# A change to a kernel

A Trainium2 kernel in raw Bass. Each change is traced through the code before it is run; then its result is given, and at the end why.

## The inputs

From the reference program:

~~~python
kernel_name = 'mk_decoder_postln_d2_seqx_r4_9d2732'
~~~

The reference program's inputs, by name, type and shape:

~~~text
x: float32 [4, 512, 256]
ctx_512: float32 [4, 1601, 128]
L0_attn_in_proj_weight: float32 [768, 256]
L0_attn_in_proj_bias: float32 [768]
L0_attn_out_proj_weight: float32 [256, 256]
L0_attn_out_proj_bias: float32 [256]
L0_xattn_Wq: float32 [256, 256]
L0_xattn_bq: float32 [256]
L0_xattn_Wk: float32 [128, 256]
L0_xattn_bk: float32 [256]
L0_xattn_Wv: float32 [128, 256]
L0_xattn_bv: float32 [256]
L0_ffn_w_router: float32 [16, 256]
L0_ffn_gate_up_proj: float32 [16, 256, 1024]
L0_ffn_down_proj: float32 [16, 512, 256]
L0_ffn_w_gate: float32 [512, 256]
L0_ffn_w_up: float32 [512, 256]
L0_ffn_w_down: float32 [256, 512]
L1_attn_wq_w: float32 [256, 256]
L1_attn_wq_b: float32 [256]
L1_attn_wk_w: float32 [256, 256]
L1_attn_wk_b: float32 [256]
L1_attn_wv_w: float32 [256, 256]
L1_attn_wv_b: float32 [256]
L1_attn_wo_w: float32 [256, 256]
L1_attn_wo_b: float32 [256]
L1_xattn_Wq: float32 [256, 256]
L1_xattn_bq: float32 [256]
L1_xattn_Wk: float32 [128, 256]
L1_xattn_bk: float32 [256]
L1_xattn_Wv: float32 [128, 256]
L1_xattn_bv: float32 [256]
L1_xattn_Wo: float32 [256, 256]
L1_xattn_bo: float32 [256]
L1_ffn_Wq: float32 [256, 256]
L1_ffn_routers: float32 [255, 256]
L1_ffn_leaf_keys: float32 [256, 256]
L1_ffn_leaf_values: float32 [256, 256]
L1_ffn_Wout_w: float32 [256, 256]
L1_ffn_Wout_b: float32 [256]
~~~

## The kernel

This version passes the check below. Parts that the changes do not touch are left out, as marked.

~~~python
from contextlib import ExitStack
import numpy as np
import concourse.bass as bass
from concourse import mybir
F32 = mybir.dt.float32
BF16 = mybir.dt.bfloat16
I32 = mybir.dt.int32
ALU = mybir.AluOpType
ACT = mybir.ActivationFunctionType
AX = mybir.AxisListType.X
P = 128
B, L, D = 4, 512, 256
N = B * L
T = N // P
TB = L // P
KD = D // P
H, HD = 16, 16
CTX, CD = 1601, 128
CT = -(-CTX // P)
E, F = 16, 512
FC = F // P
BANK = 512
EPS = 1e-5
SCALE = HD ** -0.5
G = 4
# ... lines 26 to 40 left out
def ctx_rows(kt):
    return min(P, CTX - kt * P)
class Env:
    pass
class Tail:
    def __init__(self, env, c, name, banks, tiles, kc, behind=0, inputs=True, copied=False):
        self.env, self.tiles, self.kc, self.banks, self.behind = env, tiles, kc, banks, behind
        self.tc = tc = len(tiles(0))
        self.ring = ring = TB // tc
        self.shared = banks[0] == banks[2]
        sb, sem = env.alloc(c)
        self.cT = sb(name + "_cT", [P, ring, KD, tc * P], F32) if inputs else None
        self.r = sb(name + "_r", [P, ring, tc, D], F32)
        self.st = sb(name + "_st", [P, ring, tc, 6], F32)
        self.mv = sb(name + "_mv", [P, ring, tc, 2], F32)
        self.ve = sb(name + "_ve", [P, ring, tc], F32)
        self.rstd = sb(name + "_rstd", [P, ring, tc], F32)
        self.s_cT_ps = sem(name + "_cT_ps")
        self.s_cT = sem(name + "_cT")
        self.s_proj = sem(name + "_proj")
        self.s_pr = sem(name + "_pr") if copied else None
        self.s_xb = sem(name + "_xb")
        self.s_r = sem(name + "_r")
        self.s_st = sem(name + "_st")
        self.s_mv = sem(name + "_mv")
        self.s_ve = sem(name + "_ve")
        self.s_rstd = sem(name + "_rstd")
        self.s_xn = sem(name + "_xn")
        self.s_xT_ps = sem(name + "_xT_ps")
        self.s_xT = sem(name + "_xT")
    def ps(self, which, c):
        width = 2 * BANK // self.ring
        at = self.banks[which] * BANK + c % self.ring * width
        return self.env.PS[:, at:at + width]
# ... lines 75 to 82 left out
    def turn(self, pe, ps, i, src):
        for k in range(KD):
            at = (k * self.tc + i) * P
            last = pe.transpose(ps[:, at:at + P], src[:, k * P:(k + 1) * P], self.env.ident)
        return last
    def pe_in(self, pe, c, nat, ready):
# ... lines 89 to 91 left out
        for i in range(self.tc):
            ready(i)
            last = self.turn(pe, self.ps(0, c), i, nat(i))
        last.then_inc(self.s_cT_ps, 1)
    def act_in(self, act, c):
        act.wait_ge(self.s_cT_ps, c + 1)
        self.free(act, self.s_proj, c)
        act.activation(self.cT[:, c % self.ring, :, :].rearrange("p k n -> p (k n)"), self.ps(0, c),
                       ACT.Copy).then_inc(self.s_cT, 1)
    def pe_proj(self, pe, c, w, lhs=None):
# ... lines 102 to 105 left out
        for i in range(self.tc):
            for k in range(self.kc):
                last = pe.matmul(self.ps(1, c)[:, i * D:(i + 1) * D], lhs(i, k), w(k),
                                 start=(k == 0), stop=(k == self.kc - 1))
        last.then_inc(self.s_proj, 1)
    def act_proj(self, act, c):
        act.wait_ge(self.s_proj, c + 1)
        self.free(act, self.s_xn, c)
        act.activation(self.r[:, c % self.ring, :, :].rearrange("p t n -> p (t n)"), self.ps(1, c),
                       ACT.Copy).then_inc(self.s_pr, 1)
# ... lines 116 to 123 left out
    def dve_sum(self, dve, c, biased=True):
# ... lines 125 to 128 left out
        dve.tensor_tensor(self.r[:, c % self.ring, :, :], self.ps(1, c).rearrange("p (t n) -> p t n", t=self.tc),
# ... lines 130 to 145 left out
    def dve_apply(self, dve, c):
        u = c % self.ring
        dve.wait_ge(self.s_rstd, c + 1)
        for i, t in enumerate(self.tiles(c)):
            last = dve.tensor_scalar(self.env.x[:, t, :], self.r[:, u, i, :], self.mv[:, u, i, 0:1],
                                     self.rstd[:, u, i:i + 1], ALU.subtract, ALU.mult)
# ... lines 152 to 155 left out
    def pe_out(self, pe, c):
        pe.wait_ge(self.s_xn, c + 1)
        self.free(pe, self.s_xT, c)
        for i, t in enumerate(self.tiles(c)):
            last = self.turn(pe, self.ps(2, c), i, self.env.x[:, t, :])
        last.then_inc(self.s_xT_ps, 1)
    def act_out(self, act, c):
# ... lines 163 to 165 left out
        width = self.tc * P
        for k in range(KD):
            last = act.activation(xT[:, k], self.ps(2, c)[:, k * width:(k + 1) * width].rearrange("p (t n) -> p t n", n=P),
                                  ACT.Copy)
# ... lines 170 to 180 left out
class Split:
    def __init__(self, env, c, name, width, bias, dst, slots, ring, rope=None, width_of=None):
        self.env, self.width, self.bias, self.dst, self.rope, self.ring = env, width, bias, dst, rope, ring
        self.width_of = width_of or (lambda n: width)
        self.slots = slots
        self.per = lambda n: sum(len(slot_runs(run)) for run in slots(n))
        sb, sem = env.alloc(c)
        self.rest = sb(name + "_rest", [P, ring, width], F32)
        if rope:
            self.ta = sb(name + "_ta", [P, 2, width], F32)
            self.tb = sb(name + "_tb", [P, 2, width], F32)
            self.whole = sb(name + "_whole", [P, ring, width], F32)
        self.parts = sb(name + "_parts", [P, ring, 3, width], BF16)
        self.s_full = sem(name + "_full")
        if rope:
            self.s_rot = sem(name + "_rot")
            self.s_whole = sem(name + "_whole")
        self.s_hi = sem(name + "_hi")
        self.s_rest = sem(name + "_rest")
        self.s_mid = sem(name + "_mid")
        self.s_lo = sem(name + "_lo")
        self.s_out = [sem(f"{name}_out{u}") for u in range(ring)]
    def freed(self, pe, n):
        pe.wait_ge(self.s_rot if self.rope else self.s_rest, n + 1)
    def act_hi(self, act, n, ps):
        u = n % self.ring
        if n >= self.ring:
            act.wait_ge(self.s_out[u], 16 * self.per(n) * (n // self.ring))
        if self.rope:
            act.wait_ge(self.s_whole, n + 1)
            act.activation(self.parts[:, u, 0, 0:self.width_of(n)], self.whole[:, u, :], ACT.Copy).then_inc(self.s_hi, 1)
        else:
            act.wait_ge(self.s_full, n + 1)
            act.activation(self.parts[:, u, 0, 0:self.width_of(n)], ps, ACT.Identity, bias=self.bias(n)).then_inc(self.s_hi, 1)
    def act_mid(self, act, n):
        act.wait_ge(self.s_rest, n + 1)
        act.activation(self.parts[:, n % self.ring, 1, 0:self.width_of(n)], self.rest[:, n % self.ring, 0:self.width_of(n)], ACT.Copy).then_inc(self.s_mid, 1)
    def dve_rot(self, dve, n, full, ps_a, ps_b):
        u = n % 2
        ba, bb = self.bias(n)
        dve.wait_ge(self.s_full, full)
# ... lines 222 to 225 left out
    def dve_rest(self, dve, n, ps=None):
        u = n % self.ring
        dve.wait_ge(self.s_hi, n + 1)
        if n >= self.ring:
            dve.wait_ge(self.s_lo, n - self.ring + 1)
        if self.rope:
            dve.tensor_tensor(self.rest[:, u, 0:self.width_of(n)], self.whole[:, u, :], self.parts[:, u, 0, 0:self.width_of(n)],
                              ALU.subtract).then_inc(self.s_rest, 1)
        else:
            dve.scalar_tensor_tensor(self.rest[:, u, 0:self.width_of(n)], ps, self.bias(n), self.parts[:, u, 0, 0:self.width_of(n)],
                                     ALU.add, ALU.subtract).then_inc(self.s_rest, 1)
    def pool_whole(self, pool, n):
        u = n % self.ring
        pool.wait_ge(self.s_rot, n + 1)
        if n >= self.ring:
            pool.wait_ge(self.s_rest, n - self.ring + 1)
        pool.tensor_tensor(self.whole[:, u, :], self.ta[:, n % 2, :], self.tb[:, n % 2, :], ALU.add).then_inc(self.s_whole, 1)
    def pool_lo(self, pool, n):
        u = n % self.ring
        pool.wait_ge(self.s_mid, n + 1)
        pool.tensor_tensor(self.parts[:, u, 2, 0:self.width_of(n)], self.rest[:, u, 0:self.width_of(n)], self.parts[:, u, 1, 0:self.width_of(n)],
                           ALU.subtract).then_inc(self.s_lo, 1)
    def sp_out(self, sp, n):
        sp.wait_ge(self.s_lo, n + 1)
        for dst, parts in zip(self.dst(n), self.slots(n)):
            for s0, slots, j, same in slot_runs(parts):
                src = self.parts[:, n % self.ring, j:j + (1 if same else slots), 0:self.width_of(n)]
                if same:
                    src = src.to_broadcast([P, slots, self.width_of(n)])
                to = dst if len(parts) == 1 else dst[:, s0:s0 + slots, :]
                sp.dma_start(to, src).then_inc(self.s_out[n % self.ring], 16)
# ... lines 257 to 262 stand in the diff
        sb, sem = env.alloc(c)
        self.v = sb(name + "_v", [P, 2, 4, H * VW], F32)
        self.s_zero = sem(name + "_zero")
        self.s_ones = sem(name + "_ones")
        self.s_full = sem(name + "_vfull")
        self.s_v = sem(name + "_v")
        self.s_out = [sem(f"{name}_vout{u}") for u in range(2)]
        self.sent = [0, 0]
        self.sent_before = []
        for n, (b, kts, rows) in enumerate(items):
            self.sent_before.append(self.sent[n % 2])
            self.sent[n % 2] += 16 * len(kts)
# ... lines 275 to 279 left out
    def act_copy(self, act, n, ps):
        b, kts, rows = self.items[n]
        k = len(kts)
        if n == 0:
            act.wait_ge(self.s_ones, 1)
        act.wait_ge(self.s_full, n + 1)
        if n >= 2:
            act.wait_ge(self.s_out[n % 2], self.sent_before[n])
        out = self.v[0:rows, n % 2, 0:k, :].rearrange("p k (h w) -> p (k h) w", w=VW)[:, :, 0:HD]
        act.activation(out, ps[0:rows, 0:k * D].rearrange("p (h d) -> p h d", d=HD), ACT.Copy).then_inc(self.s_v, 1)
    def sp_out(self, sp, n):
        b, kts, rows = self.items[n]
        sp.wait_ge(self.s_v, n + 1)
        for i, kt in enumerate(kts):
            sp.dma_start(self.dst[b * G:(b + 1) * G, kt * P:kt * P + rows, :].rearrange("g p n -> p g n"),
                         self.v[0:rows, n % 2, i, :].rearrange("p (g n) -> p g n", g=G)).then_inc(self.s_out[n % 2], 16)
    def sp_end(self, sp):
        for u in range(2):
            sp.wait_ge(self.s_out[u], self.sent[u])
def l0_attn(nc, env):
    w, PS = env.w, env.PS
# ... lines 301 to 318 stand in the diff
        half = sb("half", [P, 2, D], F32)
        sc = sb("sc", [P, B, B, H], F32)
        mx = sb("mx", [P, B, H], F32)
# ... lines 322 to 354 left out
        with nc.Block() as block:
            @block.sync
            def _(sp):
# ... lines 358 to 363 left out
                for b in range(B):
                    sp.dma_start(env.ctxT[:, b * CTX:(b + 1) * CTX], env.d["ctxT"][:, b * CTX:(b + 1) * CTX]).then_inc(s_c[b], 16)
                    if b == 0:
                        sp.dma_start(env.x[:, :, :], env.d["x"].rearrange("(t p) n -> p t n", p=P)).then_inc(s_x, 16)
                sp.dma_start(env.cf[:, CF_FIRST:CF], env.d["cf"][:, CF_FIRST:CF]).then_inc(s_wc, 16)
# ... lines 369 to 375 stand in the diff
            @block.tensor
            def _(pe):
# ... lines 378 to 398 left out
                def pair(p):
                    b, m = divmod(p // 2, KD)
# ... lines 401 to 408 stand in the diff
                                         env.ctxT[:, b * CTX + q:b * CTX + e], start=True, stop=True)
                    last.then_inc(keys.s_full, 1)
                    vb, kts, rows = vitems[p]
                    pe.wait_ge(s_c[vb], 16)
                    if p >= 1:
                        pe.wait_ge(val.s_v, p)
                    for j, kt in enumerate(kts):
                        last = pe.matmul(V_PS[0:rows, j * D:(j + 1) * D],
                                         env.ctxT[:, vb * CTX + kt * P:vb * CTX + kt * P + rows], w["x_wv"],
                                         start=True, stop=True)
                    last.then_inc(val.s_full, 1)
# ... lines 420 to 426 left out
                def output(c, read):
                    pe.wait_ge(s_qkv, read)
# ... lines 429 to 435 stand in the diff
                                      start=(k == 0), stop=(k == KD - 1))
                    for k in range(KD):
# ... lines 438 to 447 left out
                for c in range(TB):
# ... lines 449 to 451 left out
                    pair(4 * c)
# ... lines 453 to 458 left out
                    pair(4 * c + 1)
                    if ahead:
                        project(c + 1, 2)
                    pair(4 * c + 2)
# ... lines 463 to 466 left out
                    pair(4 * c + 3)
# ... lines 468 to 472 left out
            def _(act):
# ... lines 474 to 478 left out
                act.activation(env.cb[:, :], env.cf[:, 0:P], ACT.Copy)
                def read(c, s):
# ... lines 481 to 483 left out
                    act.activation(qkv[:, c % 2, s, :].rearrange("p (e n) -> p e n", e=2),
                                   PS[:, 0:2 * BANK].rearrange("p (e n) -> p e n", e=2)[:, :, 0:W3 // 2],
                                   ACT.Copy).then_inc(s_qkv, 1)
# ... lines 487 to 495 stand in the diff
                    ahead = c + 1 < TB
                    if ahead:
                        read(c + 1, 0)
                    pair(4 * c)
# ... lines 500 to 509 left out
                    pair(4 * c + 1)
                    if ahead:
                        read(c + 1, 2)
                    pair(4 * c + 2)
# ... lines 514 to 517 left out
                    pair(4 * c + 3)
# ... lines 519 to 521 left out
                act.activation(env.wf[:, :], W_PS[:, 0:KD * CD + 1], ACT.Copy)
                tail.act_out(act, TB - 1)
            @block.gpsimd
            def _(pool):
# ... lines 526 to 529 left out
                for i in range(0, ETILES, ZR):
                    n = min(ZR, ETILES - i)
                    pool.dma_start(env.xg[i * P:(i + n) * P, :].rearrange("(a p) n -> p a n", p=P),
# ... lines 533 to 547 stand in the diff
                steps = [0]
                def link(ins):
# ... lines 550 to 557 stand in the diff
                    for s in range(B):
                        pr = prod[:, s % 2, :, :].rearrange("p t (h d) -> p t h d", d=HD)
                        link(dve.tensor_tensor(pr, v5[:, s, :, 0:HD].unsqueeze(1).to_broadcast([P, B, H, HD]),
# ... lines 561 to 568 stand in the diff
                                      mx[:, :, :].unsqueeze(2).to_broadcast([P, B, B, H]),
                                      ALU.subtract).then_inc(s_sh, 1)
                    if c >= 1:
# ... lines 572 to 574 left out
                    link(dve.tensor_reduce(sm[:, :, :], ex[:, :, :, :].rearrange("p s t h -> p s h t"), AX, ALU.add))
                    link(dve.reciprocal(rs[:, :, :], sm[:, :, :]))
                    link(dve.tensor_tensor(ex[:, :, :, :], ex[:, :, :, :],
# ... lines 578 to 584 stand in the diff
                                              v5[:, :, :, 2 * HD:3 * HD], ALU.mult)
                        if s == B - 1:
                            m.then_inc(s_used, 1)
                            dve.wait_ge(s_used, c + 1)
                        else:
# ... lines 590 to 599 stand in the diff
                dve.memset(ones3[:, :], 1.0)
                link(dve.tensor_copy(bpart[:, 0, :], b3))
                link(dve.tensor_tensor(brow[:, 0, :], b3, bpart[:, 0, :], ALU.subtract))
                link(dve.tensor_copy(bpart[:, 1, :], brow[:, 0, :]))
                link(dve.tensor_tensor(brow[:, 1, :], brow[:, 0, :], bpart[:, 1, :], ALU.subtract))
# ... lines 605 to 616 left out
def l0_xattn(nc, env):
# ... lines 618 to 620 left out
    M_PS = PS[:, 6 * BANK:7 * BANK]
    O_PS = PS[:, 7 * BANK:8 * BANK]
    env.logits = M_PS[:, P:P + T * E]
# ... lines 624 to 629 stand in the diff
        qk = sb("qk", [P, N], F32)
        pr = sb("pr", [P, 2, CTX], F32)
        pT = sb("pT", [P, 2, CT, P], F32)
# ... lines 633 to 666 left out
        env.s_fw = sem("f_w")
        ROUNDS = ((0, 8), (8, CT))
        SPLIT = BANK // P
        bank = lambda n: PS[:, n * BANK:(n + 1) * BANK]
        with nc.Block() as block:
# ... lines 672 to 683 stand in the diff
                    for m in range(KD):
                        last = pe.matmul(bank(4 + b), wf[:, m * CD:(m + 1) * CD], env.xT[:, m, b * L:(b + 1) * L],
                                         start=(m == 0), stop=(m == KD - 1))
                    last.then_inc(s_fps, 1)
                def scores(t):
# ... lines 689 to 693 left out
                    for q in range(0, CTX, BANK):
                        e = min(q + BANK, CTX)
                        last = pe.matmul(S_PS[:, q:e], qk[:, t * P:(t + 1) * P],
                                         env.ctxT[:, b * CTX + q:b * CTX + e], start=True, stop=True)
                    last.then_inc(s_sps, 1)
                def turn(t, n):
                    k0, k1 = ROUNDS[n]
# ... lines 701 to 708 left out
                    for kt in range(k0, k1):
                        rows = ctx_rows(kt)
                        last = pe.transpose(P_PS[0:rows, (kt - k0) * P:(kt - k0 + 1) * P],
                                            pr[:, t % 2, kt * P:kt * P + rows], env.ident)
                    last.then_inc(s_pps, 1)
                def values(t):
# ... lines 715 to 723 left out
                    for n, (k0, k1) in enumerate(ROUNDS):
                        pe.wait_ge(s_pTa, 2 * t + n + 1)
                        for kt in range(k0, k1):
# ... lines 727 to 765 left out
            def _(act):
                def folded(b):
                    act.wait_ge(s_fps, b + 1)
                    act.activation(qk[:, b * L:(b + 1) * L], bank(4 + b), ACT.Identity,
                                   bias=wf[:, KD * CD:KD * CD + 1]).then_inc(s_f, 1)
                folded(0)
                folded(1)
                def turned(t, n):
# ... lines 774 to 776 left out
                    k0, k1 = ROUNDS[n]
                    last = act.activation(pT[:, t % 2, k0:k0 + SPLIT, :].rearrange("p k n -> p (k n)"),
                                          P_PS[:, 0:BANK], ACT.Copy)
                    if n == 1:
                        rows = ctx_rows(CT - 1)
                        last = act.activation(pT[0:rows, t % 2, CT - 1, :], P_PS[0:rows, BANK:BANK + P], ACT.Copy)
                    last.then_inc(s_pTa, 1)
                for t in range(T + 3):
                    if 1 <= t <= T:
                        turned(t - 1, 0)
                    if t >= 3:
# ... lines 788 to 793 stand in the diff
                        act.wait_ge(s_nb, t + 1)
                        act.activation(pr[:, t % 2, :], S_PS[:, 0:CTX], ACT.Exp, bias=nb[:, t:t + 1],
                                       accum_out=rsum[:, t:t + 1]).then_inc(s_pr, 1)
# ... lines 797 to 799 left out
                    if 1 <= t <= T:
                        act.wait_ge(s_zps, t)
                        act.activation(zT[:, (t - 1) % 2, :], M_PS[:, 0:P], ACT.Copy).then_inc(s_z, 1)
            @block.gpsimd
            def _(pool):
                pool.wait_ge(s_cq, 1)
                for t in range(T):
# ... lines 807 to 812 stand in the diff
            def _(dve):
                steps = [0]
                def link(ins):
# ... lines 816 to 824 left out
                def shift(t):
                    dve.wait_ge(s_sps, t + 1)
                    dve.tensor_reduce(mxs[:, t:t + 1], S_PS[:, 0:CTX], AX, ALU.max).then_inc(s_mx, 1)
                    dve.wait_ge(s_mx, t + 1)
                    link(dve.tensor_tensor(top[:, t:t + 1], mxs[:, t:t + 1], cq[:, t:t + 1], ALU.add))
                    dve.tensor_tensor(nb[:, t:t + 1], cq[:, t:t + 1], top[:, t:t + 1], ALU.subtract).then_inc(s_nb, 1)
                def norm(t):
# ... lines 832 to 843 left out
                    dve.tensor_scalar(env.x[:, t, :], r[:, t % 2, :], mv[:, 0:1], rstd[:, 0:1],
                                      ALU.subtract, ALU.mult).then_inc(s_xn, 1)
# ... lines 846 to 849 left out
                dve.tensor_scalar(cq[:, :], cx[:, :], crow[:, D:D + 1], None, ALU.add).then_inc(s_cq, 1)
                dve.wait_ge(s_cq, 1)
# ... lines 852 to 857 stand in the diff
                        norm(t - 2)
def l0_ffn(nc, env, hb):
    w, PS = env.w, env.PS
    R = 3
    with ExitStack() as c_:
        sb, sem = env.alloc(c_)
# ... lines 864 to 886 left out
        assert max(after_tile) < LAST
# ... lines 888 to 917 left out
        with ExitStack() as c2:
            sb2, sem2 = env.alloc(c2)
# ... lines 920 to 957 left out
            with nc.Block() as block:
# ... lines 959 to 1041 left out
                def _(act):
                    def turn(j, u):
# ... lines 1044 to 1046 left out
                        act.activation(xtT[:, u, :, :].rearrange("p k n -> p (k n)"), T_PS[:, 0:D], ACT.Copy).then_inc(s_t, 1)
# ... lines 1048 to 1082 left out
                def _(dve):
# ... lines 1084 to 1123 left out
                    link(dve.tensor_tensor(st[:, :], end, nt[:, :], ALU.subtract))
# ... lines 1125 to 1153 left out
def combine_and_prepare(nc, env, hT, xs, slot, hb):
# ... lines 1155 to 1162 left out
    with ExitStack() as c_:
        _, sem = env.alloc(c_)
        tail = Tail(env, c_, "t2", (0, 0, 2), PAIR_TILES, FC, inputs=False)
# ... lines 1166 to 1168 left out
        def bias(n):
# ... lines 1170 to 1175 left out
        val = Values(env, c_, "sv", [(b, tuple(range(TB)), P) for b in range(B)], env.vs)
        sp_ = Split(env, c_, "sqk", L, bias, dst, lambda n: [(part,) for part in SLOTS[blocks[n][1]]], 4,
                    rope=lambda n: (env.cos, env.sin_neg if blocks[n][2] == 0 else env.sin))
        pair = lambda item: PS[:, (4 + 2 * (item % 2)) * BANK:(6 + 2 * (item % 2)) * BANK]
        item_of = lambda n: 3 * (n // 4) + n % 4 // KD
        def item_free(pe, item):
            b, what = divmod(item - 2, 3)
            if b >= 0:
                pe.wait_ge(val.s_v, b + 1) if what == 2 else sp_.freed(pe, 4 * b + KD * what + 1)
        def store(sp, n):
            if n % 4 == 3:
                val.sp_out(sp, n // 4)
            sp_.sp_out(sp, n)
        with nc.Block() as block:
# ... lines 1190 to 1211 left out
            def _(pe):
                for c in range(STEPS):
# ... lines 1214 to 1218 left out
                    for n in blocks_at(c):
# ... lines 1220 to 1226 left out
                        last.then_inc(sp_.s_full, 1)
                        if n % 4 == 3:
# ... lines 1229 to 1234 left out
                            last.then_inc(val.s_full, 1)
# ... lines 1236 to 1250 left out
            def _(dve):
                for c in range(STEPS):
# ... lines 1253 to 1262 left out
                    for n in blocks_at(c):
                        m = blocks[n][2]
                        ps = pair(item_of(n))
# ... lines 1266 to 1281 left out
class LaterKeys:
    def __init__(self, split, val, store, late, rest):
        self.split, self.val, self.store, self.late, self.rest = split, val, store, late, rest
    def landed(self, engine, b):
        engine.wait_ge(self.val.s_out[b % 2], 16 * TB * (b // 2 + 1))
# ... lines 1287 to 1289 left out
class HeadBuffers:
    RING = 3
    def __init__(self, env, c, name, NK, causal, qp, kp, vp, Q=None):
        self.NK, self.causal, self.qp, self.kp, self.vp = NK, causal, qp, kp, vp
        self.LOADS = 4 + (4 if causal else 4 * PROD)
        self.ring = self.RING
        sb, _ = env.alloc(c)
        self.K = sb(name + "_K", [P, self.RING, G * NK], BF16)
        self.Q = Q if Q is not None else sb(name + "_Q", [P, self.RING, G, L], BF16)
    def grow(self, env, c, name, ring):
        sb, sem = env.alloc(c)
# ... lines 1301 to 1323 left out
    def load_k(self, sp, g, u):
        for half in range(2):
            for odd in range(2):
                at, to = base(odd), place(0, half)
                if self.causal:
                    sp.dma_start(self.k(u)[at:at + HALF, to:to + G // 2, :],
                                 self.kp(g, half)[:, odd:G:2, :]).then_inc(self.s_kq[u], 16)
                else:
                    for j, part in enumerate(K_PARTS[half]):
                        sp.dma_start(self.k(u)[at + j:at + HALF:PROD, to:to + G // 2, :],
                                     self.kp(g, part)[:, odd:G:2, :]).then_inc(self.s_kq[u], 16)
class LaterQueries:
    def __init__(self, env, tail, split):
        self.env, self.tail, self.split = env, tail, split
    def ps(self, n):
        return self.env.PS[:, n % 4 * BANK:(n % 4 + 1) * BANK]
    def project(self, pe, n, out, ks=range(KD)):
        env, (b, m) = self.env, divmod(n, KD)
# ... lines 1342 to 1345 left out
        if k == KD - 1:
            last.then_inc(self.split.s_full, 1)
    def stored(self, engine):
        self.split.sp_end(engine, B * KD)
def heads_loop(nc, env, name, hb, OT, keys=None, queries=None):
    PS = env.PS
    NK, causal = hb.NK, hb.causal
    R = 5 if causal else hb.RING
    KT = -(-NK // P)
    PAIRS = KT * G // 2
# ... lines 1356 to 1386 left out
    with ExitStack() as c:
        sb, sem = env.alloc(c)
# ... lines 1389 to 1416 left out
        with nc.Block() as block:
            @block.sync
            def _(sp):
# ... lines 1420 to 1425 left out
                def reload(g, u):
                    sp.wait_ge(s_2, g * PAIRS + PAIRS)
# ... lines 1428 to 1452 left out
            def _(pool):
# ... lines 1454 to 1464 left out
                def triangle(g, kt):
                    pool.wait_ge(s_exp, g * PAIRS + (kt + 1) * (G // 2))
# ... lines 1467 to 1481 left out
                pool.wait_ge(keys.split.s_lo, keys.rest[-1] + 1)
# ... lines 1483 to 1491 left out
            def _(pe):
# ... lines 1493 to 1495 left out
                def unit(g, u, n, first):
# ... lines 1497 to 1507 left out
                    else:
                        width = (qt + 1) * P if causal else BANK
# ... lines 1510 to 1518 left out
                def scores(g, u, kt, h, first):
# ... lines 1520 to 1522 left out
                    if g or p >= 2:
                        pe.wait_ge(s_exp, g * PAIRS + (p - 1))
                    r = rows(kt)
                    w_ = L - q0(kt)
# ... lines 1527 to 1534 left out
                def values(g, u, kt, first):
# ... lines 1536 to 1541 left out
                    else:
                        pe.wait_ge(s_exp, g * PAIRS + (kt + 1) * (G // 2))
# ... lines 1544 to 1586 left out
            def _(act):
                def output(g):
                    act.wait_ge(s_pv, g * KT + (PR + KT))
                    act.activation(OT[:, g:g + 1, :].rearrange("p g n -> p (g n)"), O_PS, ACT.Copy).then_inc(s_ot, 1)
                def group(g, u, before):
                    for kt in range(KT):
                        act.wait_ge(s_pv, g * KT + (kt + 1))
                        r = rows(kt)
                        w_ = L - q0(kt)
                        for h in range(0, G, 2):
                            p = (kt * G + h) // 2
                            act.wait_ge(s_2, g * PAIRS + (p + 1))
# ... lines 1599 to 1604 left out
                if causal:
# ... lines 1606 to 1609 left out
                    act.wait_ge(keys.split.s_lo, keys.rest[-1] + 1)
# ... lines 1611 to 1622 left out
            def _(dve):
                def unit(g, n):
# ... lines 1625 to 1631 left out
                    elif causal:
                        k1 = (qt + 1) * P
                        dve.tensor_tensor_reduce(src[:, 0:k1], src[:, 0:k1], env.later[:, L - k1:L], 1.0, -3e38,
# ... lines 1635 to 1647 left out
                def low(g):
                    dve.wait_ge(s_step, g + 1)
                    dve.scalar_tensor_tensor(mh[:, :, 1, :], by(g), -1.0, mh[:, :, 0, :], ALU.mult, ALU.subtract).then_inc(s_mh, 1)
# ... lines 1651 to 1653 left out
                for g in range(GROUPS):
                    for n in range(U):
                        unit(g, n)
                        if causal and (g, n) in rest_after:
                            keys.split.dve_rest(dve, rest_after[g, n])
                        if not causal and not g and n in split_after:
                            queries.split.dve_rest(dve, split_after[n], queries.ps(split_after[n]))
# ... lines 1661 to 1673 left out
def heads_tail(nc, env, name, OT, wo, bo, bv, hb=None):
# ... lines 1675 to 1678 left out
    with ExitStack() as c_:
        sb, sem = env.alloc(c_)
        tail = Tail(env, c_, name, (2, 4, 2), PAIR_TILES, KD, behind=3)
        if queries:
            sp_ = Split(env, c_, "xq", L, lambda n: w["x_bq"][:, n % KD:n % KD + 1],
# ... lines 1684 to 1699 left out
        with nc.Block() as block:
            @block.tensor
            def _(pe):
# ... lines 1703 to 1710 left out
                def query_block(n):
                    if n >= 2:
                        sp_.freed(pe, n - 2)
# ... lines 1714 to 1734 left out
            def _(act):
                for c in range(STEPS):
                    for n in blocks_at(c):
                        sp_.act_hi(act, n, Q_PS(n))
# ... lines 1739 to 1742 left out
                    for n in blocks_at(c):
                        sp_.act_mid(act, n)
            @block.gpsimd
            def _(pool):
                pool.wait_ge(s_bias, 1)
                for c in range(STEPS):
# ... lines 1749 to 1756 left out
                    for n in blocks_at(c):
                        sp_.pool_lo(pool, n)
            @block.vector
            def _(dve):
# ... lines 1761 to 1772 left out
                for c in range(STEPS):
# ... lines 1774 to 1781 left out
                    for n in blocks_at(c):
                        sp_.dve_rest(dve, n, Q_PS(n))
            if queries:
                @block.sync
                def _(sp):
                    def keys(g):
                        sp.wait_ge(s_ones, 2 * g + 2)
                        hb.load_k(sp, g, g)
                    keys(0)
                    for dst, src in env.loads["d"]:
                        sp.dma_start(dst, src).then_inc(s_wd, 16)
                    keys(1)
                    for n in range(KD):
                        sp_.sp_out(sp, n)
                    sp_.sp_end(sp, KD)
                    hb.load_q(sp, 0, 0)
                    for n in range(KD, 2 * KD):
                        sp_.sp_out(sp, n)
                    sp.wait_ge(s_wd, 16 * len(env.loads["d"]))
    return later if queries else None
def l1_tree(nc, env):
# ... lines 1803 to 1807 left out
    with ExitStack() as c_:
        sb, sem = env.alloc(c_)
        tail = Tail(env, c_, "t5", (2, 4, 6), PAIR_TILES, KD)
# ... lines 1811 to 1821 left out
        s_out = sem("d_out")
        with nc.Block() as block:
            @block.tensor
            def _(pe):
                for n, (a, b_, width) in enumerate((("d_wq", "d_rT", NG), ("d_lvT", "d_woT", D))):
                    for m in range(KD):
                        for k in range(KD):
                            last = pe.matmul(PS[:, n * BANK + m * M:n * BANK + m * M + width], w[a][:, k, m * P:(m + 1) * P],
                                             w[b_][:, k, 0:width], start=(k == 0), stop=(k == KD - 1))
# ... lines 1831 to 1851 left out
            def _(act):
                act.wait_ge(s_wps, 1)
                act.activation(wr[:, :, 0:NG], PS[:, 0:KD * M].rearrange("p (k n) -> p k n", k=KD)[:, :, 0:NG],
                               ACT.Copy).then_inc(s_w, 1)
                act.wait_ge(s_wps, 2)
                act.activation(lw[:, :, :], PS[:, BANK:BANK + KD * D].rearrange("p (k n) -> p k n", k=KD),
                               ACT.Copy).then_inc(s_w, 1)
# ... lines 1859 to 1908 left out
            def _(sp):
                for c in range(CHUNKS):
                    sp.wait_ge(tail.s_xn, c + 1)
                    sp.dma_start(env.d["out"][c * TC * P:(c + 1) * TC * P, :].rearrange("(t p) n -> p t n", p=P),
                                 env.x[:, c * TC:(c + 1) * TC, :]).then_inc(s_out, 16)
                sp.wait_ge(s_out, 16 * CHUNKS)
# ... lines 1915 to 1925 left out
COLS = {"x_bk": "a", "c0_bq": "c", "c0_bk": "c", "s_bq": "1", "s_bk": "1", "x_bq": "1", "s_bv": "1", "x_bv": "1"}
def build(nc, d):
    env = Env()
    env.d = d
    with ExitStack() as ctx:
        layer_sems = []
        def alloc(c):
            def sb(name, shape, dt):
                return c.enter_context(nc.sbuf_tensor(name, shape, dt))
            def sem(name, keep=False):
                handle = nc.alloc_semaphore(name)
                if not keep:
                    layer_sems.append(handle)
                return handle
            return sb, sem
# ... lines 1941 to 1951 left out
                nc.release_semaphore(handle)
            layer_sems.clear()
# ... lines 1954 to 1959 stand in the diff
        env.ks = scratch("ks", (B * D * len(SLOTS["k"]), L), BF16)
        env.qs = scratch("qs", (B * D * len(SLOTS["q"]), L), BF16)
        env.vs = scratch("vs", (GROUPS, L, G * VW), F32)
        env.xg = scratch("xg", (ETILES * P, D), F32)
        env.yg = scratch("yg", (ETILES * P, D), F32)
        env.xg_t = env.xg.rearrange("(j p) n -> j p n", p=P)
        env.yg_t = env.yg.rearrange("(j p) n -> j p n", p=P)
        env.gu_t, env.dn_t = d["f_gu"], d["f_dn"]
        psum = ctx.enter_context(nc.psum_tensor("psum", [P, 8 * BANK], F32))
        env.PS = psum[:, :]
        env.x = sb("x_sb", [P, T, D], F32)
        env.xT = sb("xT_sb", [P, KD, N], F32)
        env.cf = sb("cf_sb", [P, CF], F32)
        env.cb = sb("cb_sb", [P, P], BF16)
        mh = sb("mhalf", [P, TB], F32)
        env.mhalf = mh[:, :]
        at = 0
        parts = []
        for n in (P, P, P, E, E, ETILES, L, L, L, L):
            parts.append(env.cf[:, at:at + n])
            at += n
        env.ident, env.tri, env.ones, env.iota16, env.thr16, env.iota32, env.cos, env.sin, env.sin_neg, env.later = parts
        env.identb = env.cb[:, :]
        env.w, env.loads = {}, {"a": [], "c": [], "f": [], "1": [], "d": []}
        def weights(layer, c, region=None):
            sbw, _ = alloc(c)
# ... lines 1986 to 2016 left out
        with ExitStack() as c0:
            sbc, _ = alloc(c0)
            ctxT_sb = sbc("ctxT_sb", [CD, B * CTX], F32)
# ... lines 2020 to 2029 left out
        kx_part = lambda g, j: env.kx.rearrange("(g h d) j n -> j g d h n", g=GROUPS, d=HD)[j][g]
# ... lines 2031 to 2036 left out
        with ExitStack() as c1:
            sb1, _ = alloc(c1)
            OT = sb1("OT", [P, GROUPS, L], F32)
            heads_loop(nc, env, "sa", sa, OT, keys=later_keys)
            with ExitStack() as c2:
                xa = HeadBuffers(env, c2, "xa", CTX, False, stacks(env.qx), kx_part, env.vx, Q=sa.Q)
# ... lines 2043 to 2054 left out
    put(np.eye(P, dtype=np.float32))
# ... lines 2056 to 2068 left out
def kernel(**inputs):
# ... lines 2070 to 2076 left out
    arrays = {
        "x": c(a["x"].reshape(N, D)), "xT": c(a["x"].reshape(N, D).T), "ctx": c(a["ctx_512"]),
        "ctxT": c(a["ctx_512"].reshape(B * CTX, CD).T), "cf": cf,
# ... lines 2080 to 2089 left out
        "x_bk": cols(a["L1_xattn_bk"]), "x_wv": c(a["L1_xattn_Wv"]), "x_bv": cols(a["L1_xattn_bv"]),
# ... lines 2091 to 2102 left out
~~~

## The check

Each version is built for the chip and then run in the instruction-level simulator with its race detector on. The run must end, and the outputs must be finite and agree with the reference within bounds. A version can fail by a data race, a semaphore race, a deadlock, NaN or inf, wrong values, a read of memory that it has not written, or a refusal by the build. The simulator fills memory that was never written with NaN and refuses most reads of bytes that still belong to an earlier tile. The race detector takes semaphore waits and drains, with what follows from them, as order. Queue order serves between TensorE's matmuls and transposes, except in the row-tile case below; on another engine it does not order a compute instruction's write after an earlier compute instruction's read, whatever the distance. It also counts as data races, when nothing orders them, two engines on one PSUM bank and 32-partition quadrant, reads included; two matmuls from different row tiles of one tiling mode into one bank and quadrant; and two Pool instructions in which different Q7 cores both read or both write the same 16 partitions, the cores being counted from each operand's start partition. A wait on an engine's compute instruction covers its earlier compute instructions. Most reads of SBUF or PSUM bytes last written under another tensor's name are refused, padding included.

## Change 1, to the kernel above

~~~diff
--- before.py
+++ after.py
@@ -257,6 +257,86 @@
     def sp_end(self, sp, blocks):
         for u in range(self.ring):
             sp.wait_ge(self.s_out[u], 16 * self.per(u) * ((blocks - u + self.ring - 1) // self.ring))
+class WholeKeys:
+    KH = -(-CTX // 2)
+    PIECES = 2 * B * KD
+    def __init__(self, env, c):
+        self.env = env
+        sb, sem = env.alloc(c)
+        self.k = sb("kw_k", [P, 2, self.KH], F32)
+        self.s_full = sem("kw_full")
+        self.s_k = sem("kw_k")
+        self.s_out = [sem(f"kw_out{u}") for u in range(2)]
+    @classmethod
+    def cut(cls, n):
+        return n % 2 * cls.KH, min(n % 2 * cls.KH + cls.KH, CTX)
+    @classmethod
+    def width(cls, n):
+        return cls.cut(n)[1] - cls.cut(n)[0]
+    @classmethod
+    def home(cls, env, n):
+        k0, k1 = cls.cut(n)
+        return env.kw[n // 2 * P:(n // 2 + 1) * P, k0:k1]
+    def act_copy(self, act, n, ps, bias):
+        u = n % 2
+        act.wait_ge(self.s_full, n + 1)
+        if n >= 2:
+            act.wait_ge(self.s_out[u], 16 * (n // 2))
+        act.activation(self.k[:, u, 0:self.width(n)], ps, ACT.Identity, bias=bias).then_inc(self.s_k, 1)
+    def sp_out(self, sp, n):
+        sp.wait_ge(self.s_k, n + 1)
+        sp.dma_start(self.home(self.env, n), self.k[:, n % 2, 0:self.width(n)]).then_inc(self.s_out[n % 2], 16)
+    def sp_end(self, sp):
+        for u in range(2):
+            sp.wait_ge(self.s_out[u], 16 * self.PIECES // 2)
+class KeyParts:
+    def __init__(self, env, c):
+        self.env = env
+        sb, sem = env.alloc(c)
+        KH = WholeKeys.KH
+        self.whole = sb("kp_whole", [P, 2, KH], F32)
+        self.rest = sb("kp_rest", [P, 2, KH], F32)
+        self.parts = sb("kp_parts", [P, 2, 3, KH], BF16)
+        self.s_in = [sem(f"kp_in{u}") for u in range(2)]
+        self.s_hi = sem("kp_hi")
+        self.s_rest = sem("kp_rest")
+        self.s_mid = sem("kp_mid")
+        self.s_lo = sem("kp_lo")
+        self.s_out = [sem(f"kp_out{u}") for u in range(2)]
+    def sp_load(self, sp, n):
+        if n >= 2:
+            sp.wait_ge(self.s_rest, n - 1)
+        sp.dma_start(self.whole[:, n % 2, 0:WholeKeys.width(n)], WholeKeys.home(self.env, n)).then_inc(self.s_in[n % 2], 16)
+    def act_hi(self, act, n):
+        u, w_ = n % 2, WholeKeys.width(n)
+        act.wait_ge(self.s_in[u], 16 * (n // 2 + 1))
+        if n >= 2:
+            act.wait_ge(self.s_out[u], 16 * (n // 2))
+        act.activation(self.parts[:, u, 0, 0:w_], self.whole[:, u, 0:w_], ACT.Copy).then_inc(self.s_hi, 1)
+    def dve_rest(self, dve, n):
+        u, w_ = n % 2, WholeKeys.width(n)
+        dve.wait_ge(self.s_hi, n + 1)
+        if n >= 2:
+            dve.wait_ge(self.s_lo, n - 1)
+        dve.tensor_tensor(self.rest[:, u, 0:w_], self.whole[:, u, 0:w_], self.parts[:, u, 0, 0:w_],
+                          ALU.subtract).then_inc(self.s_rest, 1)
+    def act_mid(self, act, n):
+        u, w_ = n % 2, WholeKeys.width(n)
+        act.wait_ge(self.s_rest, n + 1)
+        act.activation(self.parts[:, u, 1, 0:w_], self.rest[:, u, 0:w_], ACT.Copy).then_inc(self.s_mid, 1)
+    def pool_lo(self, pool, n):
+        u, w_ = n % 2, WholeKeys.width(n)
+        pool.wait_ge(self.s_mid, n + 1)
+        pool.tensor_tensor(self.parts[:, u, 2, 0:w_], self.rest[:, u, 0:w_], self.parts[:, u, 1, 0:w_],
+                           ALU.subtract).then_inc(self.s_lo, 1)
+    def sp_out(self, sp, n):
+        k0, k1 = WholeKeys.cut(n)
+        sp.wait_ge(self.s_lo, n + 1)
+        sp.dma_start(self.env.kx[n // 2 * P:(n // 2 + 1) * P, :, k0:k1],
+                     self.parts[:, n % 2, :, 0:k1 - k0]).then_inc(self.s_out[n % 2], 16)
+    def sp_end(self, sp):
+        for u in range(2):
+            sp.wait_ge(self.s_out[u], 16 * WholeKeys.PIECES // 2)
 class Values:
     def __init__(self, env, c, name, items, dst):
         self.env, self.items, self.dst = env, items, dst
@@ -301,18 +381,14 @@
     W3 = 3 * D
     tiles = lambda c: [s * TB + c for s in range(B)]
     PAIRS = 4 * TB
-    KH = -(-CTX // 2)
-    kcut = lambda p: (p % 2 * KH, min(p % 2 * KH + KH, CTX))
     vitems = [(b, kts, ctx_rows(kts[-1])) for b in range(B) for kts in ((0, 1, 2, 3), (4, 5, 6, 7), (8, 9, 10, 11), (12,))]
-    assert PAIRS == len(vitems) == 2 * B * KD
+    assert PAIRS == len(vitems) == WholeKeys.PIECES
     V_PS = PS[:, 4 * BANK:6 * BANK]
     K_PS = PS[:, 6 * BANK:8 * BANK]
     with ExitStack() as c_:
         sb, sem = env.alloc(c_)
         tail = Tail(env, c_, "t0", (2, 0, 2), tiles, KD, copied=True)
-        keys = Split(env, c_, "xk", KH, lambda p: w["x_bk"][:, p // 2 % KD:p // 2 % KD + 1],
-                     lambda p: [env.kx[p // 2 * P:(p // 2 + 1) * P, :, kcut(p)[0]:kcut(p)[1]]], lambda p: [range(3)], 2,
-                     width_of=lambda p: kcut(p)[1] - kcut(p)[0])
+        keys = WholeKeys(env, c_)
         val = Values(env, c_, "xv", vitems, env.vx)
         qkv = sb("qkv", [P, 2, B, W3], F32)
         prod = sb("prod", [P, 2, B, D], F32)
@@ -369,7 +445,7 @@
                 for p in range(PAIRS):
                     keys.sp_out(sp, p)
                     val.sp_out(sp, p)
-                keys.sp_end(sp, PAIRS)
+                keys.sp_end(sp)
                 val.sp_end(sp)
                 sp.wait_ge(s_wc, 16 * (len(env.loads["c"]) + 1))
                 sp.wait_ge(s_zd, 16 * -(-ETILES // ZR))
@@ -401,8 +477,8 @@
                     if p % (2 * KD) == 0:
                         pe.wait_ge(s_c[b], 16)
                     if p >= 1:
-                        keys.freed(pe, p - 1)
-                    k0, k1 = kcut(p)
+                        pe.wait_ge(keys.s_k, p)
+                    k0, k1 = WholeKeys.cut(p)
                     for q in range(k0, k1, BANK):
                         e = min(q + BANK, k1)
                         last = pe.matmul(K_PS[:, q - k0:e - k0], w["x_wk"][:, m * P:(m + 1) * P],
@@ -429,7 +505,7 @@
                     tail.pe_proj(pe, c, lambda k: w["a0_out"][:, k, :])
                 def matrices():
                     pe.wait_ge(s_wc, LOADS_C)
-                    keys.freed(pe, PAIRS - 1)
+                    pe.wait_ge(keys.s_k, PAIRS)
                     for m in range(KD):
                         for k in range(KD):
                             pe.matmul(W_PS[:, m * CD:(m + 1) * CD], w["c0_wqT"][:, k, m * P:(m + 1) * P], w["c0_wkT"][:, k, :],
@@ -487,9 +563,8 @@
                 def pair(p):
                     if p == 0:
                         act.wait_ge(s_wa, 16 * (len(env.loads["a"]) - 2))
-                    keys.act_hi(act, p, K_PS[:, 0:kcut(p)[1] - kcut(p)[0]])
+                    keys.act_copy(act, p, K_PS[:, 0:WholeKeys.width(p)], w["x_bk"][:, p // 2 % KD:p // 2 % KD + 1])
                     val.act_copy(act, p, V_PS)
-                    keys.act_mid(act, p)
                 for s in range(B):
                     read(0, s)
                 for c in range(TB):
@@ -533,15 +608,10 @@
                                    zt[:, :].unsqueeze(1).to_broadcast([P, n, D])).then_inc(s_zd, 16)
                 pool.wait_ge(s_wa, 16 * (len(env.loads["a"]) - 2))
                 pool.wait_ge(s_x, 16)
-                def pair(p):
-                    keys.pool_lo(pool, p)
                 for c in range(TB):
                     tail.pool_residual(pool, c, lambda t: w["a0_bout"])
-                    pair(4 * c)
                     if c >= 1:
                         tail.pool_rstd(pool, c - 1)
-                    for j in range(1, 4):
-                        pair(4 * c + j)
                 tail.pool_rstd(pool, TB - 1)
             @block.vector
             def _(dve):
@@ -550,8 +620,6 @@
                     steps[0] += 1
                     ins.then_inc(s_dve, 1)
                     dve.wait_ge(s_dve, steps[0])
-                def pair(p):
-                    keys.dve_rest(dve, p, K_PS[:, 0:kcut(p)[1] - kcut(p)[0]])
                 def attend(c):
                     v5 = qkv[:, c % 2, :, :].rearrange("p s (h n) -> p s h n", n=3 * HD)
                     dve.wait_ge(s_qkv, B * (c + 1))
@@ -561,8 +629,6 @@
                                                v5[:, :, :, HD:2 * HD], ALU.mult))
                         last = dve.tensor_reduce(sc[:, s, :, :].rearrange("p t h -> p (t h)"),
                                                  prod[:, s % 2, :, :].rearrange("p t (h d) -> p (t h) d", d=HD), AX, ALU.add)
-                        if s == 1:
-                            pair(4 * c)
                     link(last)
                     link(dve.tensor_reduce(mx[:, :, :], sc[:, :, :, :].rearrange("p s t h -> p s h t"), AX, ALU.max))
                     dve.tensor_tensor(sc[:, :, :, :], sc[:, :, :, :],
@@ -578,7 +644,6 @@
                                            rs[:, :, :].unsqueeze(2).to_broadcast([P, B, B, H]), ALU.mult))
                     if c >= 2:
                         dve.wait_ge(tail.s_cT_ps, c - 1)
-                    pair(4 * c + 1)
                     for s in range(B):
                         pr = prod[:, s % 2, :, :].rearrange("p t (h d) -> p t h d", d=HD)
                         m = dve.tensor_tensor(pr, ex[:, s, :, :].unsqueeze(3).to_broadcast([P, B, H, HD]),
@@ -590,10 +655,7 @@
                             link(m)
                         link(dve.tensor_tensor(half[:, :, :], prod[:, s % 2, 0:2, :], prod[:, s % 2, 2:4, :], ALU.add))
                         last = dve.tensor_tensor(cx[:, c % 2, s, :], half[:, 0, :], half[:, 1, :], ALU.add)
-                        if s == 2:
-                            pair(4 * c + 2)
                     last.then_inc(s_cx, 1)
-                    pair(4 * c + 3)
                 b3 = w["a0_bin"]
                 dve.wait_ge(s_w0, 16 * 2)
                 dve.wait_ge(s_const, 16)
@@ -624,6 +686,10 @@
     with ExitStack() as c_:
         sb, sem = env.alloc(c_)
         ctx_sb = sb("ctx_sb", [P, B, CT, CD], F32)
+        kp = KeyParts(env, c_)
+        PIECES = WholeKeys.PIECES
+        pieces_at = lambda t: (0, 1) if t == 1 else (t,) if 2 <= t < PIECES else ()
+        assert PIECES <= T
         wf, crow = env.wf, env.crow
         byc = sb("byc", [P, T, D], F32)
         cx = sb("cx0", [P, T], F32)
@@ -672,12 +738,19 @@
             @block.sync
             def _(sp):
                 full = (CT - 1) * P
+                for n in range(2):
+                    kp.sp_load(sp, n)
                 for b in range(B):
                     sp.dma_start(ctx_sb[:, b, 0:CT - 1, :],
                                  env.d["ctx"][b, 0:full, :].rearrange("(k p) n -> p k n", p=P)).then_inc(s_c[b], 16)
                     sp.dma_start(ctx_sb[0:ctx_rows(CT - 1), b, CT - 1, :], env.d["ctx"][b, full:CTX, :]).then_inc(s_c[b], 16)
                 for dst, src in env.loads["f"]:
                     sp.dma_start(dst, src).then_inc(env.s_fw, 16)
+                for n in range(PIECES):
+                    if n + 2 < PIECES:
+                        kp.sp_load(sp, n + 2)
+                    kp.sp_out(sp, n)
+                kp.sp_end(sp)
             @block.tensor
             def _(pe):
                 def fold(b):
@@ -788,6 +861,10 @@
                         act.wait_ge(s_xps, t - 2)
                         act.activation(env.xT[:, :, (t - 3) * P:(t - 2) * P],
                                        O_PS[:, D:2 * D].rearrange("p (k n) -> p k n", k=KD), ACT.Copy).then_inc(s_xT, 1)
+                    for n in pieces_at(t):
+                        kp.act_hi(act, n)
+                    for n in pieces_at(t - 1):
+                        kp.act_mid(act, n)
                     if 1 <= t <= T:
                         turned(t - 1, 1)
                     if t < T:
@@ -807,6 +884,8 @@
                     last = pool.tensor_tensor(env.x[:, t, :], env.x[:, t, :], w["c0_bv"], ALU.add)
                 last.then_inc(s_xb, 1)
                 for t in range(T):
+                    for n in pieces_at(t + 1):
+                        kp.pool_lo(pool, n)
                     pool.wait_ge(s_ve, t + 1)
                     pool.tensor_tensor(rstd[:, :], ve[:, :], env.mhalf[:, 0:1], ALU.pow).then_inc(s_rstd, 1)
             @block.vector
@@ -852,6 +931,8 @@
                 for t in range(T + 2):
                     if 1 <= t <= T:
                         turned(t - 1)
+                    for n in pieces_at(t - 1):
+                        kp.dve_rest(dve, n)
                     if t < T:
                         shift(t)
                     if t >= 2:
@@ -1954,6 +2035,7 @@
         env.alloc, env.next_layer = alloc, next_layer
         sb, sem = alloc(ctx)
         scratch = lambda name, shape, dt: nc.dram_tensor(name, shape, dt, kind="Internal").ap()
+        env.kw = scratch("kw", (B * D, CTX), F32)
         env.kx = scratch("kx", (B * D, 3, CTX), BF16)
         env.qx = scratch("qx", (2, B * H * HALF, L), BF16)
         env.vx = scratch("vx", (GROUPS, CTX, G * VW), F32)
~~~

### Trace

1. The diff, hunk by hunk.
 - New `WholeKeys`: buffer `kw_k` [P,2,801] F32, semaphores `s_full`, `s_k`, `s_out[0..1]`. New `KeyParts`: `kp_whole`, `kp_rest` (F32), `kp_parts` (BF16), each with two slots, and `s_in[2]`, `s_hi`, `s_rest`, `s_mid`, `s_lo`, `s_out[2]`.
 - `l0_attn`: the `Split` named `xk` becomes `WholeKeys`; `sp_end` loses its argument; PE waits on `s_k` instead of `freed`; ACT does `act_copy` in place of `act_hi`/`act_mid`; the Pool and DVE `pair` calls go.
 - `l0_xattn`: `KeyParts`, `pieces_at`; SP loads and stores; ACT `act_hi`/`act_mid`; Pool `pool_lo`; DVE `dve_rest`.
 - `build`: new DRAM scratch `kw` (1024, 1601) F32.

2. Shapes. `KH = 801`; `cut(0) = (0, 801)`, `cut(1) = (801, 1601)`, widths 801 and 800. `PIECES = 2*4*2 = 16`. `home` for n = 15 takes rows 896:1024 of 1024. The pair's `b, m = divmod(p // 2, KD)` gives row block `b*KD + m = p // 2`, and the bias index `p // 2 % KD` is `m`. The indices agree.

3. PE against ACT on K_PS (banks 6 and 7). Pair p waits `pe.wait_ge(keys.s_k, p)`, meaning copies 0..p-1 are finished. ACT is now the only reader of those banks for keys, and `s_k` is attached to the reading activation. Pair 0 needs none; pair 15 waits for 15; `matrices` waits for 16. The overwrite is ordered.

4. `kw_k` slots. For n = 2, ACT waits `s_out[0] >= 16`, posted by piece 0's DMA. For n = 15, it waits `s_out[1] >= 112`, that is pieces 1, 3, ..., 13, seven of them. One DMA per slot is in flight, since the next store follows the copy that waited. `sp_end` asks `16*16//2 = 128` of each slot, eight stores each. In the first layer SP waits only on `s_k`, which depends on ACT and PE, with no path back except the stores already issued in order. No cycle is seen here.

5. Does removing the DVE `pair` calls uncover a write after a read within `attend`? In the score loop, s = 2 writes `prod[0]`, which the unlinked reduce of s = 0 reads. The `link` on s = 1's `tensor_tensor` was issued after that reduce, so its wait covers it. In the second loop, `half` is rewritten at s + 1 after `link(m)`, or after the `s_used` wait at s = 3; both are later than the previous read of `half`. The printed part stays ordered. The lines following `attend` in its caller are left out.

6. DRAM handover. `keys.sp_end(sp)` makes SP wait for all `kw` stores before the first block ends, and SP itself issues the `kw` loads later. The Trainium skill's DMA page says that the full completion count means that the data has landed, so the loads read written bytes.

7. `KeyParts` slot logic without regard to queue order. `sp_load(n)` waits `s_rest >= n-1`, that is `dve_rest(n-2)` finished, which itself followed `act_hi(n-2)`; so `whole` is free. `act_hi(n)` waits for `s_in[u] >= 16*(n//2+1)` and `s_out[u] >= 16*(n//2)`. `dve_rest(n)` waits `s_lo >= n-1`. The data protection is complete; liveness remains.

8. ACT's queue in `l0_xattn`. `pieces_at(1) = (0, 1)`, `pieces_at(2) = (2,)`, `pieces_at(0) = ()`. The lines are
 `for n in pieces_at(t): kp.act_hi(act, n)` and then `for n in pieces_at(t - 1): kp.act_mid(act, n)`.
 At t = 1: `act_hi(0)`, `act_hi(1)`, no mid. At t = 2: `act_hi(2)` first, then `act_mid(0)`, `act_mid(1)`.

9. Can `act_hi(2)` start before `act_mid(0)`? Its waits are `s_in[0] >= 32` and, since n = 2, `self.s_out[0] >= 16`. The first needs `sp_load(2)`, which waits `s_rest >= 1`; DVE's `dve_rest(0)` at its t = 2 needs only `s_hi >= 1`, so that can come. The second needs the DMA of `sp_out(0)`, the only increment of slot 0 so far.

10. Following that one. `sp_out(0)` has `sp.wait_ge(self.s_lo, 1)`. `s_lo` is raised by `pool_lo(0)`, which has `pool.wait_ge(self.s_mid, 1)`. `s_mid` is raised only by `act_mid(0)`, and that stands on ACT behind `act_hi(2)`. The Trainium skill's PSUM page calls the ScalarE queue strict FIFO, and a wait in ACT's stream holds what follows it. So ACT waits for SP, SP for Pool, Pool for ACT: a closed cycle.

11. Is there another source of the count? `s_out` is built new per slot in `KeyParts.__init__`, and no other printed line increments `kp.s_out[0]`. The two-slot ring would need mid of piece n-2 to precede hi of piece n; the schedule places hi(2) ahead of mid(0) within one pass. Later passes share the shape: at t = 3, mid(2) follows hi(3), but hi(3) needs piece 1, whose mid was at t = 2. Only t = 2 is broken, through piece 0 being delayed beside piece 1.

12. Remaining places. Pool `pool_lo(0)` and `pool_lo(1)` come at t = 0 through `pieces_at(t + 1)`, before `s_ve`; DVE places rest at t = 2; neither breaks the cycle. Operands are legal: Pool touches only SBUF, and the DMAs do not cast. Growth in `l0_xattn` is 6408 + 6408 + 9612 = 22428 bytes per partition; the total cannot be formed because weights and other buffers are left out.

13. Weighing. Data orderings that are printed hold, and space is an open but lesser risk. The cycle at ACT t = 2 does not depend on timing: `act_hi(2)` waits for a store that needs `act_mid(0)` behind it. The forecast is a hang in the second layer.

Verdict before the run: it deadlocks (chance of passing: 3 in 100).

### Result

The version deadlocked.

~~~text
DeadlockException: Deadlock detected!
simulate(): machine quiescent with 46 timeline(s) still parked — deadlock:
  core 0 I-1122: parked on SemWait { wait: SyncWait { sync_type: semaphore, id: 154, ant_name: Some("kp_lo"), wait_mode: sem_ge_imm, wait_value: Some(1), wait_reg: None }, receive_overhead_ns: 0 }
  core 0 I-1270: parked on SemWait { wait: SyncWait { sync_type: semaphore, id: 169, ant_name: Some("c0_pTa"), wait_mode: sem_ge_imm, wait_value: Some(4), wait_reg: None }, receive_overhead_ns: 29 }
  core 0 I-1979: parked on SemWait { wait: SyncWait { sync_type: semaphore, id: 155, ant_name: Some("kp_out0"), wait_mode: sem_ge_imm, wait_value: Some(16), wait_reg: None }, receive_overhead_ns: 8 }
[cut]
~~~

## Trying a fix

Steps 9 and 10 found this fault. The `kp_out0` wait for 16 is ACT's `act_hi(2)`; the `kp_lo` wait for 1 is SP's `sp_out(0)`. The `c0_pTa` wait for 4 matches `values(1)`, downstream. The message is cut. The mids must precede the next hi.

~~~diff
--- before.py
+++ after.py
@@ -862,8 +862,8 @@
                         act.activation(env.xT[:, :, (t - 3) * P:(t - 2) * P],
                                        O_PS[:, D:2 * D].rearrange("p (k n) -> p k n", k=KD), ACT.Copy).then_inc(s_xT, 1)
+                    for n in pieces_at(t - 1):
+                        kp.act_mid(act, n)
                     for n in pieces_at(t):
                         kp.act_hi(act, n)
-                    for n in pieces_at(t - 1):
-                        kp.act_mid(act, n)
                     if 1 <= t <= T:
                         turned(t - 1, 1)
~~~

At t = 2 `act_mid(0)` and `act_mid(1)` now need only `dve_rest` of pieces whose hi ran at t = 1. They release `pool_lo(0)`, `sp_out(0)` and then `act_hi(2)`; later passes repeat this. No buffer, count or semaphore changes. ACT now meets DVE's rest before `turned(t - 1, 1)`, so a left-out wait in DVE's `turned` could close another cycle, and a race could have been hidden. Both seem unlikely. Chance of passing: 85 in 100.

The patched version passed the check.

The pass confirms that issuing the mids first ends the deadlock and uncovers no race; the patched version was not run on a chip. The patch cures the fault and keeps the whole change. Only t = 2 needed it: elsewhere `act_hi` loses its freedom to run ahead of DVE's rest. The forecast's "ACT now meets DVE's rest before `turned(t - 1, 1)`" is no new risk: the mids stood there before. The try's "The mids must precede the next hi" is stricter than the ring asks: at t = 2 only mid(0) must precede hi(2). The `c0_pTa` wait for 4 fits the printed wait in `values` at t = 1, n = 1, but other waits in this layer are left out, so that match stays a likely one.

## Why change 1 failed

The rule comes from the code and ScalarE's strict FIFO: with two slots, mid of piece n must precede hi of piece n + 2 on ACT. The kernel before the change kept that in `pair(p)`, where `keys.act_mid(act, p)` followed `keys.act_hi`. A chip would hang too (not run): the Trainium skill's page on debugging hangs names unsatisfiable semaphore waits as a cause.

The trace in hindsight. The forecast was right, and by the reported cause. Step 8 decided it by the order on ACT at t = 2, and steps 9 and 10 closed the cycle. One clause is false: step 4 says that SP in the first layer waits only on `s_k`, but `val.sp_out` also waits on `s_v`, and waits on `s_wc` and `s_zd` follow; its conclusion of no cycle there holds, since the patched version keeps that code and passes. Step 11's claim that only t = 2 breaks holds: hi(4) at t = 4 needs mid(2), issued at t = 3. Step 12's bytes recount to 6408 + 6408 + 9612 = 22428; the space total it left open is settled, since the failing version reached the simulator and the patched version passes with the same buffers. Step 5 left the lines after `attend` open; the patched version keeps that code and met no race.

To carry over. When a ring's stages are spread over a loop on an in-order engine, list that engine's order for the first trips: every stage there on which the freeing of a slot depends, even through other engines, must be issued before the stage that waits for the slot. Two pieces that start in one trip are a place to look first.
